# A change to a kernel

A Trainium2 kernel in Tile for eight cores. Each change is traced through the code before it is run; then its result is given, and at the end why.

## The inputs

From the reference program:

~~~python
kernel_name = 'mk_prb_d1_jaxref_r2_9d93a5'
~~~

The reference program's inputs, by name, type and shape, before any split over the cores:

~~~text
L0_attn_x: bfloat16 [2, 4096, 512]
L0_attn_A_ssm: bfloat16 [512, 16]
L0_attn_B_ssm: bfloat16 [512, 16]
L0_attn_C_ssm: bfloat16 [512, 16]
L0_attn_D_ssm: bfloat16 [512]
L0_attn_scale1: bfloat16 [512]
L0_attn_scale2: bfloat16 [512]
L0_attn_w1: bfloat16 [512, 2048]
L0_attn_b1: bfloat16 [2048]
L0_attn_w2: bfloat16 [2048, 512]
L0_attn_b2: bfloat16 [512]
L0_ffn_w_gate: bfloat16 [1408, 512]
L0_ffn_w_up: bfloat16 [1408, 512]
L0_ffn_w_down: bfloat16 [512, 1408]
~~~

## The kernel

This version passes the check below.

~~~python
import ml_dtypes
import numpy as np
import concourse.bass as bass
from concourse import mybir
from concourse.libnrt import (
    PhysicalAddress,
    get_dma_mask_from_physical,
    logical_to_physical_core_id,
)
BF = mybir.dt.bfloat16
F32 = mybir.dt.float32
U16 = mybir.dt.uint16
ALU = mybir.AluOpType
AF = mybir.ActivationFunctionType
AX = mybir.AxisListType.X
ET = mybir.EngineType
ALL = [list(range(8))]
def input_shard_spec():
    all8 = ("core_a", "core_b", "hbm")
    return {
        "L0_attn_x": ("core_a", ("core_b", "hbm"), None),
        "L0_attn_A_ssm": (all8, None),
        "L0_attn_B_ssm": (all8, None),
        "L0_attn_C_ssm": (all8, None),
        "L0_attn_D_ssm": (all8,),
        "L0_attn_scale1": (all8,),
        "L0_ffn_w_gate": ("core_a", ("core_b", "hbm")),
        "L0_ffn_w_up": ("core_a", ("core_b", "hbm")),
        "L0_ffn_w_down": (all8, None),
    }
def _consts():
    eye = np.eye(128, dtype=np.float32)
    mats = np.zeros((128, 128 + 128 + 8 + 512), np.float32)
    mats[:, 0:128] = eye
    mats[:, 128:256] = eye[::-1]
    for p in range(128):
        mats[p, 256 + p // 16] = 1.0
        for m in range(8):
            mats[p, 264 + m * 64:264 + (m + 1) * 64] = 1.0 if m == p // 16 else 0.0
    f = np.zeros((128, 20 + 128 + 129 + 128), np.float32)
    f[:, 0] = -np.arange(128)
    f[:, 2:4] = -1.0 / 512
    f[:, 4:6] = 1.0 / 512
    f[:, 6:8] = 1e-5
    f[:, 8:10] = 1e-6
    f[:, 10:14] = -0.5
    f[:, 14] = -1.0
    f[:, 15] = 1.0
    dt = np.exp(np.linspace(np.log(0.001), np.log(0.1), 16)).astype(np.float32)
    f[:, 20:148] = np.tile(dt, 8)[None]
    f[:, 148:277] = -np.arange(129, dtype=np.float32)[None]
    f[:, 277:405] = eye
    return mats.astype(ml_dtypes.bfloat16), f
def kernel(tc, ins, outs):
    nc = tc.nc
    full = lambda t: t[tuple(slice(None) for _ in t.shape)]
    ins = {k: full(v) for k, v in ins.items()}
    outs = [full(o) for o in outs]
    V, S, G, PE = nc.vector, nc.scalar, nc.gpsimd, nc.tensor
    x_d = ins["L0_attn_x"][0]
    out = outs[0].rearrange("b s d -> (b s) d")
    mats_np, f_np = _consts()
    mats_d = nc.inline_tensor(mats_np)
    f_d = nc.inline_tensor(f_np)
    kr_d = nc.dram_tensor("kr_d", [256, 64], BF)
    PIECES = [(c, 0, 512) for c in range(7)] + [(7, 0, 256), (7, 256, 256)]
    lands = [nc.dram_tensor(f"land{i}", [8, 128, n], BF) for i, (_, _, n) in enumerate(PIECES)]
    from contextlib import ExitStack
    with ExitStack() as es:
        P = es.enter_context(tc.sbuf_pool(name="main", bufs=1))
        ps = es.enter_context(tc.psum_pool(name="ps", bufs=1))
        es.enter_context(tc.manual_schedule(engines={ET.PE, ET.DVE, ET.Activation, ET.Pool, ET.SP}))
        def psum(tag, shape, dt=F32):
            bufs = {"gu": 4, "tp": 2, "mm": 2}[tag]
            return ps.tile(shape, dt, tag=tag, name=tag, bufs=bufs)
        def T(shape, dt=BF, name=None, tag=None, bufs=1):
            return P.tile(shape, dt, name=name, tag=tag or name, bufs=bufs)
        TT, TS = V.tensor_tensor, V.tensor_scalar
        GT = G.tensor_tensor
        act = S.activation
        wraw = T([88, 2, 2, 4, 128], name="wraw", tag="w1")
        for a, k in enumerate(("w_gate", "w_up")):
            (nc.sync, nc.scalar)[a].dma_start(out=wraw[:, :, a], in_=ins[f"L0_ffn_{k}"].rearrange("(u p n) h -> p u n h", u=2, n=4))
        xs = T([128, 8, 512], name="xs")
        xv = x_d.rearrange("(c p) d -> p c d", p=128)
        cm = T([128, mats_np.shape[1]], name="cm")
        cf = T([128, f_np.shape[1]], F32, name="cf")
        nc.sync.dma_start(out=xs[:, 0:2], in_=xv[:, 0:2])
        nc.scalar.dma_start(out=cf[:], in_=f_d[:, :])
        nc.scalar.dma_start(out=cm[:], in_=mats_d[:, :])
        nc.sync.dma_start(out=xs[:, 2:4], in_=xv[:, 2:4])
        nc.sync.dma_start(out=xs[:, 4:8], in_=xv[:, 4:8])
        ident, flip, mask8 = cm[:, 0:128], cm[:, 128:256], cm[:, 256:264]
        maskx = cm[:, 264:776]
        negj = cf[:, 0:1]
        cneg, c512, ceps, ceps6, chalf = (cf[:, 2 * i:2 * i + 2] for i in range(1, 6))
        cm1, c1 = cf[:, 14:15], cf[:, 15:16]
        dtr = cf[:, 20:148]
        iota, idf = cf[:, 148:277], cf[:, 277:405]
        abc = T([8, 3, 128], name="abc")
        for i, k in enumerate("ABC"):
            G.dma_start(out=abc[:, i], in_=ins[f"L0_attn_{k}_ssm"].rearrange("(g m) n -> g (m n)", m=8))
        s1g = T([8, 8], name="s1g")
        G.dma_start(out=s1g[:], in_=ins["L0_attn_scale1"].rearrange("(g m) -> g m", m=8))
        ds = T([1, 2, 64], name="ds")
        G.dma_start(out=ds[:, 0], in_=ins["L0_attn_D_ssm"].unsqueeze(0))
        G.dma_start(out=ds[:, 1], in_=ins["L0_attn_scale1"].unsqueeze(0))
        wgu_t = T([128, 2, 8, 704], name="wgu", tag="wgu")
        wgu = [wgu_t[:, u] for u in range(2)]
        ur = T([128, 8, 512], name="ur", tag="ur")
        ucols = ur[:].rearrange("p r (c m) -> p m (r c)", m=64)
        yr = T([128, 8, 512], name="yr")
        x1v = lambda c: yr[:, :, c * 64:(c + 1) * 64]
        wd = T([128, 8, 704], name="wd")
        xnp = T([128, 8, 4, 16, 8], name="xnp")
        xqT = T([128, 4, 1024], name="xqT")
        us = T([128, 8, 8, 64], name="us", tag="us")
        vp = T([128, 8, 8, 128], name="vp", tag="big1")
        D0 = T([128, 8, 2, 32], F32, name="D0", tag="hT7")
        kr = T([128, 2, 64], name="kr")
        si = T([128, 8, 2, 32], name="si")
        def scales(amax, np_, n, tag, bufs=1):
            s = T([128, n], name=f"s_{tag}", bufs=bufs)
            r = T([128, n], name=f"r_{tag}", bufs=bufs)
            TS(s[0:np_], amax, 1.0 / 6.0, 1e-12, op0=ALU.mult, op1=ALU.max)
            yield
            with nc.allow_low_precision("block scale reciprocal"):
                V.reciprocal(r[0:np_], s[0:np_])
                yield
            return s, r
        def scales_to(s, r, amax):
            TS(s, amax, 1.0 / 6.0, 1e-12, op0=ALU.mult, op1=ALU.max)
            yield
            with nc.allow_low_precision("block scale reciprocal"):
                V.reciprocal(r, s)
                yield
        def round4(xr, m):
            TS(m.bitcast(U16), xr.bitcast(U16), 0x7FFF, None, op0=ALU.bitwise_and)
            yield
            TS(m, m, 64.0, 96.0, op0=ALU.mult, op1=ALU.max)
            yield
            TT(xr, xr, m, op=ALU.add)
            yield
            TT(xr, xr, m, op=ALU.subtract)
            yield
        def gather(i, dst, src):
            inc = cc.remote_dma_broadcast_einops(dst, src, remote_sem=cc.sems[i], repeat="R p f -> S p R f")
            cc.wait_inc(cc.sems[i], inc, acquire=[dst])
        def exchange(i, dst, src):
            inc = cc.remote_dma_broadcast_einops(dst, src, remote_sem=cc.sems[i], rearrange="R p S f -> S p R f")
            cc.wait_inc(cc.sems[i], inc, acquire=[dst])
        def run(*gens):
            live, vals = list(enumerate(gens)), [None] * len(gens)
            while live:
                nxt = []
                for i, g in live:
                    try:
                        next(g)
                        nxt.append((i, g))
                    except StopIteration as e:
                        vals[i] = e.value
                live = nxt
            return vals[0] if len(vals) == 1 else vals
        def w_quant(u, eng):
            raw = wraw[:, u].rearrange("p a n (b j) -> p (a n b) j", j=16)
            wam = T([88, 64], F32, name="wam", bufs=2)
            V.tensor_reduce(wam[:], raw, axis=AX, op=ALU.max, apply_absolute_value=True)
            yield
            s, r = yield from scales(wam[:], 88, 64, "w", 2)
            wx = T([88, 1024], name="wx", tag="sc0", bufs=2)
            wm = T([88, 1024], name="wm", tag="sc1", bufs=2)
            wq = T([88, 1024], name="wq", tag="sc2", bufs=2)
            TT(wx[:].rearrange("p (b j) -> p b j", j=16), raw, r[0:88].unsqueeze(2).broadcast_to([88, 64, 16]), op=ALU.mult)
            yield
            yield from round4(wx[:], wm[:])
            eng.tensor_tensor(wq[:].rearrange("p (c j b) -> p c b j", b=8, j=16), wx[:].rearrange("p (c b j) -> p c b j", b=8, j=16), s[0:88].rearrange("p (c b) -> p c b", b=8).unsqueeze(3).broadcast_to([88, 8, 8, 16]), op=ALU.mult)
            yield
            return wq
        def w_send(u, wq, xr=None):
            wT = T([128, 2, 16, 22], name="wT", tag=("hT3", "hT2")[u])
            tp = psum("tp", [128, 2, 4, 88], BF)
            for a in range(2):
                for n in range(4):
                    PE.transpose(tp[:, a, n], wq[:, (a * 4 + n) * 128:(a * 4 + n + 1) * 128], ident[0:88, 0:88])
            if xr:
                x_tr(xr)
            for a in range(2):
                S.copy(wT[:, a].rearrange("p (pp n) b -> p n pp b", n=4), tp[:, a].rearrange("p n (b pp) -> p n pp b", pp=4))
            gather(u, wgu[u], wT[:].rearrange("p a j b -> p (a j b)"))
        nm = T([128, 8], F32, name="nm")
        vs = T([128, 8], F32, name="vs")
        rstd = T([128, 8], F32, name="rstd")
        kk = T([128, 8], F32, name="kk")
        nb = T([128, 8], F32, name="nb")
        def ln_sum(g):
            for c in (2 * g, 2 * g + 1):
                junk = T([128, 512], name="junk", bufs=1)
                act(junk[:], xs[:, c], AF.Identity, scale=-1.0 / 512, accum_out=nm[:, c:c + 1])
        def ln_sq(g):
            for c in (2 * g, 2 * g + 1):
                junk = T([128, 512], name="junk", bufs=1)
                act(junk[:], xs[:, c], AF.Square, bias=nm[:, c:c + 1], accum_out=vs[:, c:c + 1])
            q = slice(2 * g, 2 * g + 2)
            GT(vs[:, q], vs[:, q], c512, op=ALU.mult)
            GT(rstd[:, q], vs[:, q], ceps, op=ALU.add)
            GT(rstd[:, q], rstd[:, q], chalf, op=ALU.pow)
            GT(nb[:, q], nm[:, q], rstd[:, q], op=ALU.mult)
        fks = {}
        def ln_k(g):
            q = slice(2 * g, 2 * g + 2)
            GT(kk[:, q], rstd[:, q], rstd[:, q], op=ALU.mult)
            GT(kk[:, q], kk[:, q], vs[:, q], op=ALU.mult)
            GT(kk[:, q], kk[:, q], ceps6, op=ALU.add)
            GT(kk[:, q], kk[:, q], chalf, op=ALU.pow)
            for c in (2 * g, 2 * g + 1):
                fks[c] = T([128, 128], name="fk", bufs=4)
                GT(fks[c][:], flip, kk[:, c:c + 1].broadcast_to([128, 128]), op=ALU.mult)
        def ln_xn(g):
            for c in (2 * g, 2 * g + 1):
                act(xnp[:, c], xs[:, c].rearrange("p (k b j) -> p k j b", b=8, j=16), AF.Identity, bias=nb[:, c:c + 1], scale=rstd[:, c:c + 1])
        xn_nat = lambda c: xnp[:, c].rearrange("p k j b -> p k b j")
        def flips(g):
            for c in (2 * g, 2 * g + 1):
                fp = psum("mm", [128, 512])
                PE.matmul(fp[:], fks[c][:], xnp[:, c].rearrange("p k j b -> p (k j b)"), start=True, stop=True)
                S.copy(us[:, :, c, :].rearrange("p (k s) (b j) -> p k s b j", s=2, j=16), fp[:].rearrange("p (k j s b) -> p k s b j", k=4, j=16, s=2))
        def x_quant(c, n):
            cs = slice(c, c + n)
            xam = T([128, 64], F32, name="xam", bufs=2)
            s, r = T([128, 64], name="s_x", bufs=2), T([128, 64], name="r_x", bufs=2)
            m = n * 32
            V.tensor_reduce(xam[:, 0:m].rearrange("p (k b) -> p k b", b=8), xnp[:, cs].rearrange("p c k j b -> p (c k) b j"), axis=AX, op=ALU.max, apply_absolute_value=True)
            yield
            yield from scales_to(s[:, 0:m], r[:, 0:m], xam[:, 0:m])
            xr = T([128, 1024], name="xr", tag="sc0", bufs=2)
            xm = T([128, 1024], name="xm", tag="sc1", bufs=2)
            e = n * 512
            xrv = xr[:, 0:e].rearrange("p (k j b) -> p k j b", j=16, b=8)
            bc = lambda t: t[:, 0:m].rearrange("p (k b) -> p k b", b=8).unsqueeze(2).broadcast_to([128, n * 4, 16, 8])
            TT(xrv, xnp[:, cs].rearrange("p c k j b -> p (c k) j b"), bc(r), op=ALU.mult)
            yield
            yield from round4(xr[:, 0:e], xm[:, 0:e])
            TT(xrv, xrv, bc(s), op=ALU.mult)
            yield
            return c, n, xr
        def x_tr(cnx):
            c, n, xr = cnx
            tp = psum("tp", [128, n, 4, 128], BF)
            for i in range(4 * n):
                PE.transpose(tp[:, i // 4, i % 4], xr[:, i * 128:(i + 1) * 128], ident)
            S.copy(xqT[:, :, c * 128:(c + n) * 128].rearrange("p k (c t) -> p c k t", c=n), tp[:])
        ea = T([8, 128], F32, name="ea", tag="o", bufs=2)
        ac = T([8, 2, 128], F32, name="ac")
        om = T([8, 128], F32, name="om")
        rea = T([8, 128], F32, name="rea", tag="o", bufs=2)
        arow = T([128, 2, 8], F32, name="arow")
        dA128 = T([128, 8], F32, name="dA128")
        mc = T([128, 8, 8], name="mc")
        dsum = T([1, 64], name="dsum")
        ek = T([128, 8, 130], name="ek", tag="hT5")
        toep = T([128, 128, 64], name="toep", tag="big0")
        def par_a():
            act(ea[:], abc[:, 0], AF.Exp)
            act(rea[:], abc[:, 0], AF.Exp, scale=-1.0)
            GT(ac[:, 0], ea[:], dtr[0:8], op=ALU.mult)
        def par_a2():
            act(om[:], ac[:, 0], AF.Exp, scale=-1.0)
            GT(rea[:], rea[:], abc[:, 1], op=ALU.mult)
            GT(rea[:], rea[:], abc[:, 2], op=ALU.mult)
            GT(rea[:].rearrange("g (m n) -> g m n", n=16), rea[:].rearrange("g (m n) -> g m n", n=16), s1g[:].unsqueeze(2).broadcast_to([8, 8, 16]), op=ALU.mult)
            GT(om[:], om[:], rea[:], op=ALU.mult)
            GT(ac[:, 1], rea[:], om[:], op=ALU.subtract)
            GT(dsum[:], ds[:, 0], ds[:, 1], op=ALU.mult)
        def par_b():
            arow_p = psum("mm", [128, 2, 8])
            for i in range(2):
                PE.transpose(arow_p[:, i], ac[:, i], idf[0:8, 0:8])
            S.copy(arow[:], arow_p[:])
            act(dA128[:], arow[:, 0], AF.Exp, scale=-128.0)
            prod = T([128, 8, 129], F32, name="prod", tag="big0")
            GT(prod[:], iota.unsqueeze(1).broadcast_to([128, 8, 129]), arow[:, 0].unsqueeze(2).broadcast_to([128, 8, 129]), op=ALU.mult)
            GT(mc[:], mask8.unsqueeze(1).broadcast_to([128, 8, 8]), arow[:, 1].unsqueeze(2).broadcast_to([128, 8, 8]), op=ALU.mult)
            return prod
        def par_e(prod):
            act(ek[:, :, 0:129], prod[:], AF.Exp)
        def par_k():
            kp = psum("mm", [128, 64])
            for g in range(8):
                PE.matmul(kp[:, 8 * g:8 * g + 8], ek[:, g, 0:128], mc[:, g], start=(g == 0), stop=False)
            PE.matmul(kp[:], ident[0:1, :], dsum[:], start=False, stop=True)
            S.copy(kr[:, 0], kp[:])
            S.dma_start(out=kr_d[127:255, :], in_=kr[:, 0])
        def par_t():
            S.dma_start(out=toep[:].rearrange("p i m -> p (i m)"), in_=bass.AP(kr_d[:, :].tensor, 0, [[64, 128], [1, 8192]]))
        def par_c():
            vt = psum("tp", [128, 8, 128], BF)
            for g in range(8):
                PE.transpose(vt[:, g], ek[:, g, 0:128], ident)
            vpa = vp[:]
            vdiag = bass.AP(vpa.tensor, vpa.offset, [list(vpa.ap[0]), [1024, 8], [144, 8], [1, 16]])
            S.copy(vdiag, vt[:].rearrange("p g (m n) -> p g m n", n=16))
            G.tensor_copy(D0[:, :, :, 1:32], dA128[:].unsqueeze(2).unsqueeze(3).broadcast_to([128, 8, 2, 31]))
        so = T([128, 512], F32, name="so", tag="hT6")
        sm = T([128, 8, 8, 64], name="sm", tag="big1")
        def states():
            zp = psum("mm", [128, 8, 64])
            for g in range(8):
                for m in range(8):
                    PE.matmul(zp[:, g], vp[:, g, m], ucols[:, 8 * g + m], start=(g == 0 and m == 0), stop=(g == 7 and m == 7))
            V.tensor_tensor_scan(so[:], D0[:].rearrange("p a b c -> p (a b c)"), zp[:].rearrange("p a b -> p (a b)"), 0.0, op0=ALU.mult, op1=ALU.add)
            sov = so[:].rearrange("p (g b c) -> p g b c", g=8, b=2)
            for b in range(2):
                TT(si[:, :, b, 1:32], sov[:, :, b, 0:31], arow[:, 1].unsqueeze(2).broadcast_to([128, 8, 31]), op=ALU.mult)
            for g in range(8):
                TT(sm[:, g], si[:, g].rearrange("p b c -> p (b c)").unsqueeze(1).broadcast_to([128, 8, 64]), maskx.rearrange("p (m c) -> p m c", m=8), op=ALU.mult)
        def apply(ys, gs):
            ysv = ys[:].rearrange("p s c m -> p m (s c)")
            for g in gs:
                yp = psum(("mm", "gu")[g % 2], [128, 8, 64])
                for m in range(8):
                    PE.matmul(yp[:, m], toep[:, :, 8 * g + m], ucols[:, 8 * g + m], start=(m == 0), stop=False)
                PE.matmul(yp[:].rearrange("p m c -> p (m c)"), ek[:, g, 1:129], sm[:, g].rearrange("p m c -> p (m c)"), start=False, stop=True)
                S.copy(ysv[:, 8 * g:8 * g + 8], yp[:])
        def wd_quant(h):
            if True:
                raw = wdraw[:, h * 704:(h + 1) * 704].rearrange("p (b j) -> p b j", j=16)
                dam = T([64, 44], F32, name="dam", bufs=2)
                V.tensor_reduce(dam[:], raw, axis=AX, op=ALU.max, apply_absolute_value=True)
                yield
                s, r = yield from scales(dam[:], 64, 44, "d", 2)
                dx = T([64, 704], name="dx", tag="sc0", bufs=2)
                dm = T([64, 704], name="dm", tag="sc1", bufs=2)
                dh = T([64, 704], name="dq", tag="sc2", bufs=2)
                TT(dx[:].rearrange("p (b j) -> p b j", j=16), raw, r[0:64].unsqueeze(2).broadcast_to([64, 44, 16]), op=ALU.mult)
                yield
                yield from round4(dx[:], dm[:])
                TT(dh[:].rearrange("p (h j b) -> p h b j", h=2, j=16), dx[:].rearrange("p (h b j) -> p h b j", h=2, j=16), s[0:64].rearrange("p (h b) -> p h b", h=2).unsqueeze(3).broadcast_to([64, 2, 22, 16]), op=ALU.mult)
                yield
                return dh
        def wd_send(dq):
            wdT = T([128, 11, 64], name="wdT", tag="hT1")
            tp = psum("tp", [128, 11, 64], BF)
            for i in range(11):
                if i == 5:
                    PE.transpose(tp[0:64, 5], dq[0][:, 640:704], ident[0:64, 0:64])
                    PE.transpose(tp[64:128, 5], dq[1][:, 0:64], ident[0:64, 0:64])
                elif i < 5:
                    PE.transpose(tp[:, i], dq[0][:, i * 128:(i + 1) * 128], ident[0:64, 0:64])
                else:
                    PE.transpose(tp[:, i], dq[1][:, i * 128 - 704:i * 128 - 576], ident[0:64, 0:64])
            S.copy(wdT[:], tp[:])
            gather(4, wd[:], wdT[:].rearrange("p a b -> p (a b)"))
        hs, hTs = {}, {}
        def gate_up(c, u, eng, *fill):
            if c not in hs:
                hs[c] = T([128, 1408], name="h", bufs=7)
            h = hs[c]
            for half in range(2):
                gp = psum("gu", [128, 352])
                up = psum("gu", [128, 352])
                for a, pt in enumerate((gp, up)):
                    for k in range(4):
                        PE.matmul(pt[:], xqT[:, k, c * 128:(c + 1) * 128], wgu[u][:, half * 4 + k, a * 352:(a + 1) * 352], start=(k == 0), stop=(k == 3))
                sg = T([128, 352], name="sg", bufs=5)
                act(sg[:], gp[:], AF.Silu)
                ub = T([128, 352], name="ub", bufs=5)
                S.copy(ub[:], up[:])
                qq = half * 2 + u
                eng.tensor_tensor(h[:, qq * 352:(qq + 1) * 352], sg[:], ub[:], op=ALU.mult)
                if half < len(fill):
                    fill[half]()
        def h_quant(c, eng=None):
            h = hs[c]
            hm = T([128, 1408], name="hm", tag="sc1", bufs=2)
            am = T([128, 88], F32, name="am", bufs=2)
            V.tensor_reduce(am[:], h[:].rearrange("p (q j b) -> p q b j", q=4, j=16), axis=AX, op=ALU.max, apply_absolute_value=True)
            yield
            s, r = yield from scales(am[:], 128, 88, "h", bufs=2)
            hv = h[:].rearrange("p (q j b) -> p q j b", q=4, j=16)
            bc = lambda t: t[:].rearrange("p (q b) -> p q b", q=4).unsqueeze(2).broadcast_to([128, 4, 16, 22])
            TT(hv, hv, bc(r), op=ALU.mult)
            yield
            yield from round4(h[:], hm[:])
            (eng or G).tensor_tensor(hv, hv, bc(s), op=ALU.mult)
            yield
        def h_tr(c):
            h = hs[c]
            hT = hTs[c] = T([128, 11, 128], name=f"hT{c}")
            for lo, n in ((0, 6), (6, 5)):
                tp = psum("tp", [128, n, 128], BF)
                for i in range(n):
                    PE.transpose(tp[:, i], h[:, (lo + i) * 128:(lo + i + 1) * 128], ident)
                S.copy(hT[:, lo:lo + n], tp[:])
        ss = T([128, 8], F32, name="ss")
        r2 = T([128, 8], F32, name="r2")
        def a_x1(hf):
            for c in range(4 * hf, 4 * hf + 4):
                yv = x1v(c).rearrange("p (k r) (b j) -> p k r b j", r=2, j=16)
                TT(yv, xnp[:, c].rearrange("p k j (r b) -> p k r b j", r=2), yv, op=ALU.add)
        def a_sq(c):
            junk = T([128, 512], name="junk")
            act(junk[:].rearrange("p (r m) -> p r m", r=8), x1v(c), AF.Square, accum_out=ss[:, c:c + 1])
        def a_r2(hf):
            sl = slice(4 * hf, 4 * hf + 4)
            GT(r2[:, sl], ss[:, sl], cf[:, 4:5].broadcast_to([128, 4]), op=ALU.mult)
            GT(r2[:, sl], r2[:, sl], cf[:, 8:9].broadcast_to([128, 4]), op=ALU.add)
            GT(r2[:, sl], r2[:, sl], cf[:, 10:14], op=ALU.pow)
        def a_h2(hf):
            h2s = []
            for c in range(4 * hf, 4 * hf + 4):
                h2 = T([128, 512], name="h2", tag=("sc0", "sc2")[c % 2], bufs=2)
                h2s.append(h2)
                TS(h2[:].rearrange("p (r m) -> p r m", r=8), x1v(c), r2[:, c:c + 1], None, op0=ALU.mult)
            return h2s
        def a_tr(hf, h2s, ks=range(4)):
            for k in ks:
                tp = psum("tp", [128, 4, 128], BF)
                for i in range(4):
                    PE.transpose(tp[:, i], h2s[i][:, k * 128:(k + 1) * 128], ident)
                act(h2T[:, k, hf * 512:(hf + 1) * 512], tp[:].rearrange("p i t -> p (i t)"), AF.Copy, scale=bs[:, 16 + k:17 + k])
        def a_res(c):
            rv = res[:, c].rearrange("p (r m) -> p r m", r=8)
            GT(res[:, c], xs[:, c], b2b[:], op=ALU.add)
            GT(rv, rv, x1v(c), op=ALU.add)
        gTs = {}
        def mm1(hf, fs):
            for f in fs:
                pt = psum("gu", [128, 512])
                for k in range(4):
                    PE.matmul(pt[:], w1[:, k, f * 128:(f + 1) * 128], h2T[:, k, hf * 512:(hf + 1) * 512], start=(k == 0), stop=(k == 3))
                act(gTs[hf][:, f], pt[:], AF.Gelu, bias=bs[:, f:f + 1])
        def outp(c, piece, lo, n):
            cs = slice(lo, lo + n)
            pt = psum("mm", [128, n])
            for f in range(16):
                PE.matmul(pt[:], gTs[c // 4][:, f, (c % 4) * 128:(c % 4 + 1) * 128], w2[:, f, cs], start=(f == 0), stop=False)
            for i in range(11):
                PE.matmul(pt[:], hTs[c][:, i], wd[:].rearrange("p r (i m) -> p i r m", m=64)[:, i, lo // 64:(lo + n) // 64], start=False, stop=(i == 10))
            o = T([128, n], name="o", bufs=2)
            TT(o[:], pt[:], res[:, c, cs], op=ALU.add)
            for arm in tc.SwitchCoreId([ET.Pool, ET.SP], n=128):
                rank = arm.logical % 8
                node = arm.node_id_4 & 1
                phys = lambda k: logical_to_physical_core_id(arm.logical - rank + k, node, trn_type="TRN2")
                if rank:
                    root = phys(0)
                    pa = PhysicalAddress.from_phys(root)
                    cc.remote_dma(lands[piece][rank, :, :], o[:], remote_sem=cc.sems[5 + piece], pid=pa.pnc, routing_id=pa.rid, dma_engine_mask=get_dma_mask_from_physical(arm.pa.phys, root))
                else:
                    if piece == 0:
                        cc.wait_entry_barrier(synchronizes=[l[:, :, :] for l in lands])
                    tot = sum(bin(get_dma_mask_from_physical(phys(k), arm.pa.phys)).count("1") for k in range(1, 8))
                    cc.wait_inc(cc.sems[5 + piece], tot, acquire=[lands[piece][:, :, :]])
                    nc.sync.dma_start(out=out[c * 128:(c + 1) * 128, cs], in_=o[:])
                    if n == 512:
                        ov = out.rearrange("(r c q p) d -> c q r (p d)", r=8, c=8, q=16)[c]
                        lv = lands[piece][1:8, :, :].rearrange("r (q p) d -> q r (p d)", q=16)
                    else:
                        ov = out[:, cs].rearrange("(r c p) d -> c p r d", r=8, c=8)[c]
                        lv = lands[piece][1:8, :, :].rearrange("r p d -> p r d")
                    nc.sync.dma_start(out=ov[:, 1:8], in_=lv)
        cc = es.enter_context(tc.collective(replica_groups=ALL, shared_outs=[wgu[0], wgu[1], ur[:], yr[:], wd[:], *[l[:, :, :] for l in lands]], sems=14))
        vpz = vp[:].rearrange("p a b c -> p (a b c)").bitcast(mybir.dt.uint32)
        def warm(n):
            for _ in range(n):
                pt = psum("mm", [128, 512])
                PE.matmul(pt[:], ident, xs[:, 0], start=True, stop=True)
        G.memset(kr[:, 1], 0.0)
        nc.sync.dma_start(out=kr_d[0:127, :], in_=kr[0:127, 1])
        wdraw = T([64, 1408], name="wdraw", tag="hT4")
        nc.sync.dma_start(out=wdraw[:], in_=ins["L0_ffn_w_down"])
        G.memset(D0[:], 0.0)
        G.memset(si[:], 0.0)
        ln_sum(0)
        ln_sq(0)
        par_a()
        ln_sum(1)
        wq0 = run(w_quant(0, V))
        ln_xn(0)
        par_a2()
        ln_sq(1)
        ln_k(0)
        w_send(0, wq0)
        prod = par_b()
        warm(7)
        ln_xn(1)
        ln_sum(2)
        flips(0)
        warm(9)
        wq1, xr = run(w_quant(1, V), x_quant(0, 1))
        par_e(prod)
        ln_sq(2)
        w_send(1, wq1, xr)
        ln_k(1)
        gate_up(0, 0, G)
        par_k()
        flips(1)
        ln_xn(2)
        xr, xr23 = run(x_quant(1, 1), x_quant(2, 2))
        x_tr(xr)
        ln_sum(3)
        G.memset(vpz, 0)
        ln_sq(3)
        gate_up(1, 0, G)
        ln_k(2)
        par_t()
        gate_up(0, 1, G)
        ln_xn(3)
        x_tr(xr23)
        gate_up(1, 1, G)
        ln_k(3)
        flips(2)
        gate_up(2, 0, G)
        flips(3)
        exchange(2, ur[:], us[:].rearrange("p s c m -> p s (c m)"))
        xr45 = run(x_quant(4, 2))
        xr67 = run(x_quant(6, 2))
        gate_up(2, 1, G)
        run(h_quant(0, G))
        par_c()
        gate_up(3, 0, G)
        dq0 = run(wd_quant(0))
        x_tr(xr45)
        gate_up(3, 1, G)
        vec20 = T([20, 128], name="vec20")
        S.dma_start(out=vec20[0:16, :], in_=ins["L0_attn_b1"].rearrange("(f p) -> f p", p=128))
        S.dma_start(out=vec20[16:20, :], in_=ins["L0_attn_scale2"].rearrange("(f p) -> f p", p=128))
        b2b = T([128, 512], name="b2b")
        S.dma_start(out=b2b[:], in_=ins["L0_attn_b2"].unsqueeze(0).broadcast_to([128, 512]))
        bs = T([128, 20], F32, name="bs")
        states()
        dq1 = run(wd_quant(1))
        gate_up(4, 0, G)
        h_tr(0)
        x_tr(xr67)
        w1 = T([128, 4, 2048], name="w1")
        S.dma_start(out=w1[:], in_=ins["L0_attn_w1"].rearrange("(k p) f -> p k f", p=128))
        gate_up(4, 1, G)
        ys = T([128, 8, 8, 64], name="ys", tag="us")
        apply(ys, range(8))
        exchange(3, yr[:], ys[:].rearrange("p s c m -> p s (c m)"))
        wd_send([dq0, dq1])
        vp20 = psum("tp", [128, 20], BF)
        PE.transpose(vp20[:], vec20[:], ident[0:20, 0:20])
        S.copy(bs[:], vp20[:])
        run(h_quant(1, G))
        gate_up(5, 0, G)
        gate_up(5, 1, G)
        a_x1(0)
        h2T = T([128, 4, 1024], name="h2T", tag="ur")
        res = xs
        gate_up(6, 0, G, lambda: a_sq(0), lambda: a_sq(1))
        a_x1(1)
        h_tr(1)
        gate_up(6, 1, G, lambda: a_sq(2), lambda: a_sq(3))
        a_r2(0)
        h2s = a_h2(0)
        gate_up(7, 0, G, lambda: a_sq(4), lambda: a_sq(5))
        a_tr(0, h2s)
        gate_up(7, 1, G, lambda: a_sq(6), lambda: a_sq(7))
        a_r2(1)
        run(h_quant(2, V))
        w2 = T([128, 16, 512], name="w2", tag="wgu")
        nc.sync.dma_start(out=w2[:], in_=ins["L0_attn_w2"].rearrange("(f p) d -> p f d", p=128))
        gTs[0] = T([128, 16, 512], name="gT0", tag="big0")
        gTs[1] = T([128, 16, 512], name="gT1", tag="big1")
        mm1(0, range(6))
        h_tr(2)
        run(h_quant(3))
        h2s = a_h2(1)
        a_res(0)
        mm1(0, range(6, 10))
        a_tr(1, h2s, (0, 1))
        mm1(0, range(10, 13))
        a_tr(1, h2s, (2, 3))
        mm1(0, range(13, 16))
        h_tr(3)
        run(h_quant(4))
        a_res(1)
        mm1(1, range(0, 6))
        h_tr(4)
        run(h_quant(5))
        a_res(2)
        mm1(1, range(6, 13))
        h_tr(5)
        run(h_quant(6))
        a_res(3)
        mm1(1, range(13, 16))
        run(h_quant(7))
        for i, p in enumerate(PIECES):
            if i == 0:
                for c in range(4, 8):
                    a_res(c)
            outp(p[0], i, p[1], p[2])
            if i < 2:
                h_tr(6 + i)
~~~

## The check

Each version is built for the chip and then run in the instruction-level simulator with its race detector on. The run must end, and the outputs must be finite and agree with the reference within bounds. A version can fail by a data race, a semaphore race, a deadlock, NaN or inf, wrong values, a read of memory that it has not written, or a refusal by the build. The simulator fills memory that was never written with NaN and refuses most reads of bytes that still belong to an earlier tile. Tile gives a tile its slot at its first write; tiles of one tag take their slots in the order in which the code first writes them, while other ready work may be reordered; a deadlock over slots is found when the kernel is built.

## Change 1, to the kernel above

~~~diff
--- before.py
+++ after.py
@@ -486,22 +486,22 @@
         ln_xn(1)
         ln_sum(2)
         flips(0)
-        warm(9)
+        warm(6)
         wq1, xr = run(w_quant(1, V), x_quant(0, 1))
         par_e(prod)
         ln_sq(2)
         w_send(1, wq1, xr)
         ln_k(1)
-        gate_up(0, 0, G)
-        par_k()
-        flips(1)
+        xr1 = run(x_quant(1, 1))
+        xr23 = run(x_quant(2, 2))
+        gate_up(0, 0, G, lambda: x_tr(xr1))
         ln_xn(2)
-        xr, xr23 = run(x_quant(1, 1), x_quant(2, 2))
-        x_tr(xr)
-        ln_sum(3)
         G.memset(vpz, 0)
         ln_sq(3)
         gate_up(1, 0, G)
+        par_k()
+        flips(1)
+        ln_sum(3)
         ln_k(2)
         par_t()
         gate_up(0, 1, G)
~~~

### Trace

1. The hunk, line by line.
 - `warm(9)` becomes `warm(6)`: three fewer matmuls into PSUM tag `mm`.
 - `par_k()` and `flips(1)` move from after `gate_up(0, 0, G)` to after `gate_up(1, 0, G)`: tag `mm`, `ek`, `mc`, `kr`, `kr_d`, `fks[2:4]`, `us`.
 - `run(x_quant(1, 1), x_quant(2, 2))` splits into two runs ahead of `gate_up(0, 0, G, ...)`: tags `sc0`, `sc1`, `xam`, `s_x`, `r_x`.
 - `x_tr(xr)` becomes a fill lambda `x_tr(xr1)`: tag `tp`, `xqT`.
 - `ln_sum(3)` moves from before `G.memset(vpz, 0)` to after `flips(1)`: `junk`, `nm[:, 6:8]`.

2. `warm`. Each trip writes its own `pt` from tag `mm` with `start=True, stop=True`, and nothing reads it. No later tile holds its result, so three fewer trips remove no producer. Closed by `PE.matmul(pt[:], ident, xs[:, 0], start=True, stop=True)`.

3. The early x_quant calls. Does `x_quant(2, 2)` read chunks not yet normalised? It reads `xnp[:, 2:4]`. `ln_xn(g)` loops over `c in (2 * g, 2 * g + 1)`, so `ln_xn(1)` writes chunks 2 and 3, and it stands before `flips(0)`. Chunk 1 comes from `ln_xn(0)`. Closed.

4. Slots of `sc0`, with 2 buffers. First writes run: `wx` and `xr` of chunk 0, then `xr1`, then `xr23`. The first two are consumed by `w_quant(1, V)` and by `x_tr(xr)` inside `w_send(1, wq1, xr)`, both traced earlier. `xr1` is read by the lambda and `xr23` by `x_tr(xr23)`, both before `x_quant(4, 2)` claims a slot. The sequential runs ask for the same two live tiles as the interleaved run. `s_x` and `r_x` also have 2 slots, and their last readers are DVE ops inside the generators. No slot cycle appears.

5. The lambda. `if half < len(fill)` with one fill runs it once, at half 0. It writes `xqT[:, :, 128:256]`. `gate_up(0, 0, G)` reads columns 0:128, and `gate_up(1, 0, G)` reads 128:256 afterwards. `xr1` holds the tuple `(1, 1, xr)` that `c, n, xr = cnx` unpacks, because `run` returns `vals[0]` for one generator. Closed.

6. `par_k` later. It reads `ek` from `par_e(prod)` and `mc` from `par_b`, both earlier. Its store to `kr_d` still precedes `par_t()`. `par_c()` reads `ek` much later. Closed by `S.dma_start(out=kr_d[127:255, :], in_=kr[:, 0])` before the `toep` load.

7. `flips(1)` later. It reads `fks[2]` and `fks[3]` from `ln_k(1)`. Tag `fk` has 4 slots. `ln_k(2)` takes the slots of chunks 0 and 1, released by `flips(0)`; `ln_k(3)` takes those of 2 and 3, and stands after `flips(1)`. `us` is complete before `exchange(2, ...)`. Closed.

8. `ln_sum(3)` later. The new order is `ln_xn(2)`, `G.memset(vpz, 0)`, `ln_sq(3)`, `gate_up(1, 0, G)`, `par_k()`, `flips(1)`, `ln_sum(3)`. Who writes `nm[:, 6:8]` before `ln_sq(3)`? `ln_sq` uses `bias=nm[:, c:c + 1]` for c = 6 and 7. The only writer of `nm` is `accum_out=nm[:, c:c + 1]` in `ln_sum`; groups 0, 1 and 2 cover columns 0 to 5. Nothing presets `nm`: the memsets cover `kr`, `D0`, `si` and `vpz`.

9. Could reordering rescue it? Both are ScalarE activations, and that queue is strict FIFO, by the Trainium skill's "PSUM — Partial Sum Buffer". Dependencies follow the written order, so the later write to `nm[:, 6:8]` becomes a write after the read rather than its producer. The read precedes the write.

10. What the read yields. `nm` is a tile of its own tag with one slot, already placed by `ln_sum(0)`; its columns 6 and 7 are simply unwritten, not another tile's bytes. They hold NaN. Square of `xs + NaN` gives NaN in `junk` and in `vs[:, 6:8]`. `GT(rstd...)` carries it on, `nb[:, 6:8]` gets NaN, and `ln_xn(3)` writes NaN to `xnp[:, 6:8]`. That reaches `flips(3)`, `us`, the exchange and the output.

11. Weighing. The deciding access is the bias read of `nm[:, 6:7]` in `ln_sq(3)`, certain on every schedule. The bytes are unwritten within a placed tile, so the fault should appear as NaN in `vs` rather than as a refused read of an earlier tile; reporting it as an unwritten read is the nearest alternative. The other moved pieces close. The forecast is a failure with NaN on the way to the output.

Verdict before the run: it produces NaN or inf (chance of passing: 3 in 100).

### Result

The version read memory that it had not written, or went out of bounds.

~~~text
concourse.bass_interp.WorkerFailure: Worker process crashed during simulation: 1 (exit code 1), 2 (exit code 1), 3 (exit code 1), 4 (exit code 1), 5 (exit code 1), 6 (exit code 1), 7 (exit code 1), 8 (exit code 1)
Worker 1 raised RuntimeError: Attempt to read data for sbuf tensor nm_135 (id: 24) accessed memory that's uninitialized
(The other workers' errors are in this exception's `raised`, and on stderr.)
~~~

## Trying a fix

Step 8 of the trace found this fault. `nm_135` in the message is the tile `nm`; its columns 6 and 7 are read as `bias=nm[:, c:c + 1]` by `ln_sq(3)` before `ln_sum(3)` fills them. The repair must put that one producer back ahead of its reader.

~~~diff
--- before.py
+++ after.py
@@ -498,9 +498,9 @@
         ln_xn(2)
         G.memset(vpz, 0)
+        ln_sum(3)
         ln_sq(3)
         gate_up(1, 0, G)
         par_k()
         flips(1)
-        ln_sum(3)
         ln_k(2)
         par_t()
~~~

`ln_sum(3)` now writes `nm[:, 6:8]` before `ln_sq(3)` reads it; it needs only `xs[:, 6:8]`, loaded long before, and the single `junk` slot, whose earlier users come first in ScalarE order. No tile is added. The remaining moves keep `par_k()` before `par_t()` and `flips(1)` before `ln_k(3)`. The residual risk is an ordering fault in the split `x_quant` runs that the early stop hid, which looks small. Chance of passing: 93 in 100.

The patched version passed the check.

The run confirms that the reordered pair passes the check; the patched version was not run on a chip. The patch cures the fault, with `ln_sum(3)` again writing what `ln_sq(3)` reads. It gives up one part of the change, the later place of `ln_sum(3)` behind `flips(1)`, and keeps the rest. The kept moves passed together, so none is proven alone. Putting the producer back is not the only repair: moving `ln_sq(3)` to stand after the later `ln_sum(3)`, still ahead of `ln_xn(3)` and `ln_k(3)`, would also put the writer first.

## Why change 1 failed

The deciding rule comes from the code and the message: a read traced before its writer gets no edge from that writer, and the simulator refuses an activation's bias read of unwritten bytes. The kernel before the change was protected by calling `ln_sum(3)` ahead of `ln_sq(3)`.

A chip would also be harmed (not run): by the Trainium skill's "PSUM — Partial Sum Buffer" the ScalarE queue is a strict FIFO, so the activation would take stale bytes as its bias and give wrong variances for chunks 6 and 7.

The trace in hindsight. The trace had the cause right and the form of the failure wrong. Step 8 decided it.

Step 10 is false where it says "Square of `xs + NaN` gives NaN in `junk`" and "That reaches `flips(3)`, `us`, the exchange and the output": the simulator stopped at the read, so no NaN travelled. Step 11 is false in "the fault should appear as NaN in `vs` rather than as a refused read of an earlier tile", since the refusal covers bytes that were never written too.

The patched version keeps the split `x_quant` runs, the fill lambda and the later `par_k` and `flips(1)`, so the closures of steps 3 to 7 stand in that version under the check.

To carry over. When a reordering moves one of a pair of helpers that share a tile, list the tile's column writers and check that each column's writer is still called before its first reader. In the simulator, an activation's bias read of an unwritten column of an already placed tile is stopped at the read itself.
